# A change to a kernel

A Trainium2 kernel in Tile for eight cores. Each change is traced through the code before it is run; then its result is given, and at the end why.

## The inputs

From the reference program:

~~~python
kernel_name = 'mk_xattn_ffn_d2_seqx_r8_87a907'
~~~

The reference program's inputs, by name, type and shape, before any split over the cores:

~~~text
x: bfloat16 [16, 128, 128]
ctx_1024: bfloat16 [16, 128, 128]
L0_xattn_Wq: bfloat16 [128, 128]
L0_xattn_bq: bfloat16 [128]
L0_xattn_Wk: bfloat16 [128, 128]
L0_xattn_bk: bfloat16 [128]
L0_xattn_Wv: bfloat16 [128, 128]
L0_xattn_bv: bfloat16 [128]
L0_xattn_Wo: bfloat16 [128, 128]
L0_xattn_bo: bfloat16 [128]
L0_ffn_gate_w: bfloat16 [128, 8]
L0_ffn_gate_b: bfloat16 [8]
L0_ffn_w1: bfloat16 [8, 128, 512]
L0_ffn_b1: bfloat16 [8, 512]
L0_ffn_w2: bfloat16 [8, 512, 128]
L0_ffn_b2: bfloat16 [8, 128]
L0_ffn_ws1: bfloat16 [128, 512]
L0_ffn_bs1: bfloat16 [512]
L0_ffn_ws2: bfloat16 [512, 128]
L0_ffn_bs2: bfloat16 [128]
L1_xattn_Wq: bfloat16 [128, 1024]
L1_xattn_Wk: bfloat16 [128, 1024]
L1_xattn_Wv: bfloat16 [128, 1024]
L1_xattn_Wo: bfloat16 [1024, 128]
L1_xattn_bo: bfloat16 [128]
L1_ffn_Wg: bfloat16 [8, 128]
L1_ffn_W1: bfloat16 [8, 352, 128]
L1_ffn_W2: bfloat16 [8, 352, 128]
L1_ffn_W3: bfloat16 [8, 128, 352]
~~~

## The kernel

This version passes the check below. Lines that stand in the diff are not repeated here, as marked.

~~~python
from contextlib import ExitStack
from concourse import mybir
_B = ("core_a", "core_b", "hbm")
def input_shard_spec():
    return {
        "x": (_B, None, None),
        "ctx_1024": (_B, None, None),
        "L1_ffn_W1": (_B, None, None),
        "L1_ffn_W2": (_B, None, None),
        "L1_ffn_W3": (_B, None, None),
    }
def kernel(tc, ins, outs):
    nc = tc.nc
    dt = mybir.dt
    f32, f16, bf16 = dt.float32, dt.float16, dt.bfloat16
    AF = mybir.ActivationFunctionType
    ALU = mybir.AluOpType
    X, XY = mybir.AxisListType.X, mybir.AxisListType.XY
    PE, DVE, ACT, POOL, SP = nc.tensor, nc.vector, nc.scalar, nc.gpsimd, nc.sync
    with ExitStack() as es:
        cp = es.enter_context(tc.sbuf_pool(name="const", bufs=1))
        wp = es.enter_context(tc.sbuf_pool(name="work", bufs=2))
        pp = es.enter_context(tc.psum_pool(name="psum", bufs=1))
        def C(shape, d, name):
            return cp.tile(shape, d, name=name)
        def ps(name, b, d=f32):
            return pp.tile([128, 512 if d == f32 else 1024], d, name=name, tag=f"bank{b}", bufs=4)
        x_bf = C([128, 2, 128], bf16, "x_bf")
        ctx_bf = C([128, 2, 128], bf16, "ctx_bf")
        wq0 = C([128, 128], bf16, "wq0")
        wk0 = C([128, 128], bf16, "wk0")
        wv0 = C([128, 128], bf16, "wv0")
        wo0 = C([128, 128], bf16, "wo0")
        w1 = C([128, 9, 512], bf16, "w1")
        w2 = C([128, 9, 4, 128], bf16, "w2")
        wq1 = C([128, 1024], bf16, "wq1")
        wk1 = C([128, 1024], bf16, "wk1")
# ... lines 38 to 43 stand in the diff
        e3 = C([128, 352], bf16, "e3")
# ... lines 45 to 58 stand in the diff
        idh = C([128, 128], f16, "idh")
        nid = C([128, 128], bf16, "nid")
        sel = C([128, 16, 4, 8], bf16, "sel")
# ... lines 62 to 118 stand in the diff
            pw = ps("pwk", 1)
            PE.matmul(pw[:], lhsT=wk0[:], rhs=selv, start=True, stop=True)
            DVE.tensor_copy(wkT[:], pw[:])
            pc = ps("pc", 1, bf16)
# ... lines 123 to 182 stand in the diff
                    wta[:].rearrange("p e a f -> p e (a f)"),
                    wtm[:].rearrange("p a f -> p (a f)"),
                    remote_sem=recv,
# ... lines 186 to 215 stand in the diff
            DVE.bn_aggr(out=mv[:], in_=st[:])
            ve = W([128, 1], f32, name + "ve")
# ... lines 218 to 286 stand in the diff
                PE.matmul(po[:, k * 9 : k * 9 + 9], lhsT=pT[:, i, :], rhs=vaug[:, b, k, :], start=True, stop=True)
            po3 = po[:, 0:144].rearrange("p (s d) -> p s d", s=16)
            r = W([128, 16], f32, "a0r")
            DVE.reciprocal(r[:], po3[:, :, 8])
            o = W([128, 128], f32, "a0on")
            DVE.tensor_tensor(
                out=o[:].rearrange("p (g j d) -> p j g d", g=4, j=4),
                in0=po3[:, :, 0:8].rearrange("p (j g) d -> p j g d", j=4),
# ... lines 295 to 345 stand in the diff
                    ph[:].rearrange("p (c t) -> p c t", c=4),
                    lhsT=V[:],
                    rhs=idb[:, 32 + 4 * e : 36 + 4 * e].unsqueeze(2).to_broadcast([128, 4, 128]),
                    start=True,
                    stop=False,
                )
                for c in range(4):
                    PE.matmul(
                        ph[:, c * 128 : (c + 1) * 128], lhsT=w1[:, e, c * 128 : (c + 1) * 128], rhs=hTh[:], start=False, stop=c == 3
                    )
# ... lines 356 to 390 stand in the diff
                for i in range(4):
# ... lines 392 to 400 stand in the diff
                    for i in range(4):
                        n = half * 8 + r_ * 4 + i
                        assert slots[n] == (r_, half * 4 + i)
                        PE.matmul(
                            po[:, i * 65 : i * 65 + 65], lhsT=pT[:, n, :], rhs=v1[:, b, 2 * (half * 4 + i) + r_, :], start=True, stop=True
                        )
                    po3 = po[:, 0:260].rearrange("p (c d) -> p c d", c=4)
                    r = W([128, 4], f32, "a1r")
                    DVE.reciprocal(r[:], po3[:, :, 64])
# ... lines 410 to 496 stand in the diff
                cc.remote_dma_broadcast_einops(every[b][:], xo[b][:], remote_sem=cc.sems[b], repeat="R p f -> S p R f")
                cc.wait_inc(cc.sems[b], 16, acquire=[every[b][:]])
                SP.dma_start(out=ov[b], in_=every[b][:])
~~~

## The check

Each version is built for the chip and then run in the instruction-level simulator with its race detector on. The run must end, and the outputs must be finite and agree with the reference within bounds. A version can fail by a data race, a semaphore race, a deadlock, NaN or inf, wrong values, a read of memory that it has not written, or a refusal by the build. The simulator fills memory that was never written with NaN and refuses most reads of bytes that still belong to an earlier tile. Tile gives a tile its slot at its first write; tiles of one tag take their slots in the order in which the code first writes them, while other ready work may be reordered; a deadlock over slots is found when the kernel is built.

## Change 1, to the kernel above

~~~diff
--- before.py
+++ after.py
@@ -38,6 +38,7 @@
         wv1 = C([128, 1024], bf16, "wv1")
         wo1 = C([128, 8, 128], bf16, "wo1")
         gw = C([128, 8], bf16, "gw")
+        VA = C([128, 128], bf16, "VA")
         V = C([128, 128], bf16, "V")
         e1 = C([128, 3, 128], bf16, "e1")
         e2 = C([128, 3, 128], bf16, "e2")
@@ -45,14 +46,6 @@
         bqk = C([128, 2], bf16, "bqk")
         row = lambda k: ins[k][:].rearrange("(o d) -> o d", o=1)
         col = lambda k: ins[k][:].rearrange("(d o) -> d o", o=1)
-        SP.dma_start(out=x_bf[:], in_=ins["x"][:].rearrange("b t d -> t b d"))
-        ACT.dma_start(out=wq0[:], in_=ins["L0_xattn_Wq"][:])
-        SP.dma_start(out=ctx_bf[:], in_=ins["ctx_1024"][:].rearrange("b t d -> t b d"))
-        ACT.dma_start(out=wk0[:], in_=ins["L0_xattn_Wk"][:])
-        SP.dma_start(out=bqk[:, 0:1], in_=col("L0_xattn_bq"))
-        ACT.dma_start(out=bqk[:, 1:2], in_=col("L0_xattn_bk"))
-        SP.dma_start(out=wv0[:], in_=ins["L0_xattn_Wv"][:])
-        ACT.dma_start(out=wo0[:], in_=ins["L0_xattn_Wo"][:])
         ones = C([128, 128], f32, "ones")
         id32 = C([128, 128], f32, "id32")
         idb = C([128, 128], bf16, "idb")
@@ -62,57 +55,72 @@
         msk = C([128, 4], f32, "msk")
         nhalf = C([128, 1], f32, "nhalf")
         bpad = C([128, 512], bf16, "bpad")
-        POOL.memset(V[:], 0.0)
+        vaug = C([128, 2, 16, 9], f16, "vaug")
+        wtm = C([128, 3, 384], bf16, "wtm")
+        wta = C([128, 8, 3, 384], bf16, "wta")
+        v1 = C([128, 2, 16, 65], f16, "v1")
+        marr = [[C([128, 128], bf16, f"marr{i}{h}") for h in range(2)] for i in range(4)]
+        carr = [C([128, 128], f16, f"carr{i}") for i in range(2)]
+        selv = sel[:].rearrange("p a k d -> p (a k d)")
+        SP.dma_start(out=x_bf[:], in_=ins["x"][:].rearrange("b t d -> t b d"))
+        ACT.dma_start(out=wq0[:], in_=ins["L0_xattn_Wq"][:])
+        SP.dma_start(out=ctx_bf[:], in_=ins["ctx_1024"][:].rearrange("b t d -> t b d"))
+        ACT.dma_start(out=wk0[:], in_=ins["L0_xattn_Wk"][:])
         DVE.memset(ones[:], 1.0)
         DVE.memset(nhalf[:], -0.5)
+        DVE.memset(sel[:], 0.0)
         POOL.affine_select(
             out=id32[:], in_=ones[:], pattern=[[-1, 128]], compare_op=ALU.is_equal, fill=0.0, base=0, channel_multiplier=1
         )
-        DVE.memset(sel[:], 0.0)
         DVE.memset(bpad[:], 0.0)
-        DVE.tensor_copy(idb[:], id32[:])
-        DVE.tensor_copy(
-            sel[:, :, 0:3, :],
-            idb[:].rearrange("p (a d) -> p a d", d=8).unsqueeze(2).to_broadcast([128, 16, 3, 8]),
-        )
-        DVE.tensor_copy(idh[:], id32[:])
-        DVE.tensor_scalar(nid[:], id32[:], -1.0, None, op0=ALU.mult)
-        DVE.tensor_reduce(
-            out=msk[:], in_=id32[:].rearrange("p (j k d) -> p k j d", j=4, k=4), axis=XY, op=ALU.add, negate=True
-        )
-        selv = sel[:].rearrange("p a k d -> p (a k d)")
-        POOL.dma_start(out=V[2:3, :], in_=row("L0_xattn_bv"))
-        POOL.dma_start(out=V[3:4, :], in_=row("L0_xattn_bo"))
-        POOL.dma_start(out=V[6:7, 0:8], in_=row("L0_ffn_gate_b"))
-        POOL.dma_start(out=V[32:64, :], in_=ins["L0_ffn_b1"][:].rearrange("e (c p) -> (e c) p", c=4))
-        POOL.dma_start(out=V[64:68, :], in_=ins["L0_ffn_bs1"][:].rearrange("(c p) -> c p", c=4))
-        POOL.dma_start(out=V[4:5, :], in_=row("L0_ffn_bs2"))
-        POOL.dma_start(out=V[8:16, :], in_=ins["L0_ffn_b2"][:])
-        POOL.dma_start(out=V[5:6, :], in_=row("L1_xattn_bo"))
-        POOL.dma_start(out=V[16:24, :], in_=ins["L1_ffn_Wg"][:])
-        SP.dma_start(out=gw[:], in_=ins["L0_ffn_gate_w"][:])
+        DVE.memset(VA[:], 0.0)
+        POOL.memset(V[:], 0.0)
+        SP.dma_start(out=bqk[:, 0:1], in_=col("L0_xattn_bq"))
+        SP.dma_start(out=bqk[:, 1:2], in_=col("L0_xattn_bk"))
+        SP.dma_start(out=wv0[:], in_=ins["L0_xattn_Wv"][:])
+        SP.dma_start(out=wo0[:], in_=ins["L0_xattn_Wo"][:])
+        SP.dma_start(out=VA[2:3, :], in_=row("L0_xattn_bv"))
+        SP.dma_start(out=VA[3:4, :], in_=row("L0_xattn_bo"))
+        SP.dma_start(out=wk1[:], in_=ins["L1_xattn_Wk"][:])
+        SP.dma_start(out=wv1[:], in_=ins["L1_xattn_Wv"][:])
         SP.dma_start(out=e1[:, 0:2, :], in_=ins["L1_ffn_W1"][0, 0:256, :].rearrange("(c p) d -> p c d", c=2))
         SP.dma_start(out=e1[0:96, 2, :], in_=ins["L1_ffn_W1"][0, 256:352, :])
         SP.dma_start(out=e2[:, 0:2, :], in_=ins["L1_ffn_W2"][0, 0:256, :].rearrange("(c p) d -> p c d", c=2))
         SP.dma_start(out=e2[0:96, 2, :], in_=ins["L1_ffn_W2"][0, 256:352, :])
         SP.dma_start(out=e3[:], in_=ins["L1_ffn_W3"][0])
+        SP.dma_start(out=w1[:, 8, :], in_=ins["L0_ffn_ws1"][:])
+        SP.dma_start(out=w2[:, 8], in_=ins["L0_ffn_ws2"][:].rearrange("(c p) d -> p c d", c=4))
         for e0, e1_ in ((0, 2), (2, 5), (5, 8)):
             SP.dma_start(out=w1[:, e0:e1_, :], in_=ins["L0_ffn_w1"][e0:e1_].rearrange("e d h -> d e h"))
             SP.dma_start(out=w2[:, e0:e1_], in_=ins["L0_ffn_w2"][e0:e1_].rearrange("e (c p) d -> p e c d", c=4))
-        SP.dma_start(out=w1[:, 8, :], in_=ins["L0_ffn_ws1"][:])
-        SP.dma_start(out=w2[:, 8], in_=ins["L0_ffn_ws2"][:].rearrange("(c p) d -> p c d", c=4))
-        SP.dma_start(out=wk1[:], in_=ins["L1_xattn_Wk"][:])
-        SP.dma_start(out=wv1[:], in_=ins["L1_xattn_Wv"][:])
         SP.dma_start(out=wq1[:], in_=ins["L1_xattn_Wq"][:])
         SP.dma_start(out=wo1[:], in_=ins["L1_xattn_Wo"][:].rearrange("(c p) d -> p c d", c=8))
         def rowsel(i, n):
             return idb[:, i : i + 1].to_broadcast([128, n])
-        wqT = C([128, 512], f32, "wqT")
+        wqT = C([128, 512], bf16, "wqT")
         wkT = C([128, 512], bf16, "wkT")
         wvT = C([128, 128], bf16, "wvT")
         woT = C([128, 128], f32, "woT")
         ctxT = C([128, 2, 128], bf16, "ctxT")
-        def prep():
+        kaug = C([128, 4, 256], f16, "kaug")
+        khi = C([128, 4, 256], f16, "khi")
+        wg = C([128, 8], f32, "wg")
+        gwf = C([128, 8], f32, "gwf")
+        k1 = C([128, 2, 8, 128], f16, "k1")
+        warm = C([128, 1], f32, "warm")
+        def consts():
+            ACT.activation(warm[:], nhalf[:], AF.Exp)
+            DVE.tensor_copy(idb[:], id32[:])
+            DVE.tensor_copy(
+                sel[:, :, 0:3, :],
+                idb[:].rearrange("p (a d) -> p a d", d=8).unsqueeze(2).to_broadcast([128, 16, 3, 8]),
+            )
+            DVE.tensor_reduce(
+                out=msk[:], in_=id32[:].rearrange("p (j k d) -> p k j d", j=4, k=4), axis=XY, op=ALU.add, negate=True
+            )
+            DVE.tensor_copy(idh[:], id32[:])
+            DVE.tensor_scalar(nid[:], id32[:], -1.0, None, op0=ALU.mult)
+        def prep_q():
             pw = ps("pwq", 0)
             PE.matmul(pw[:], lhsT=wq0[:], rhs=selv, start=True, stop=True)
             ACT.copy(wqT[:], pw[:])
@@ -123,60 +131,67 @@
             for b in range(2):
                 PE.transpose(pc[:, b * 128 : (b + 1) * 128], ctx_bf[:, b, :], idb[:])
             DVE.tensor_copy(ctxT[:], pc[:, 0:256].rearrange("p (b t) -> p b t", b=2))
+        def prep_b():
             pb = ps("pb", 0)
             PE.matmul(pb[0:2, :], lhsT=bqk[:], rhs=selv, start=True, stop=True)
-            DVE.tensor_copy(bpad[0:2, :], pb[0:2, :])
+            ACT.copy(bpad[0:2, :], pb[0:2, :])
+        def pool_late():
+            for m in marr[0] + marr[1]:
+                POOL.memset(m[:], 0.0)
+            POOL.memset(vaug[:], 1.0)
+            POOL.dma_start(out=gw[:], in_=ins["L0_ffn_gate_w"][:])
+            POOL.dma_start(out=V[6:7, 0:8], in_=row("L0_ffn_gate_b"))
+            POOL.dma_start(out=V[32:64, :], in_=ins["L0_ffn_b1"][:].rearrange("e (c p) -> (e c) p", c=4))
+            POOL.dma_start(out=V[64:68, :], in_=ins["L0_ffn_bs1"][:].rearrange("(c p) -> c p", c=4))
+            POOL.dma_start(out=V[4:5, :], in_=row("L0_ffn_bs2"))
+            POOL.dma_start(out=V[8:16, :], in_=ins["L0_ffn_b2"][:])
+            POOL.dma_start(out=V[5:6, :], in_=row("L1_xattn_bo"))
+            POOL.dma_start(out=V[16:24, :], in_=ins["L1_ffn_Wg"][:])
+            POOL.memset(v1[:], 1.0)
+            POOL.memset(wtm[:], 0.0)
+            for m in carr:
+                POOL.memset(m[:], 0.0)
+                POOL.memset(m[:, 4:5], 1.0)
+        def k0(gg):
+            pk = ps("pk", gg)
+            for k in range(2):
+                g = 2 * gg + k
+                o = pk[:, k * 256 : (k + 1) * 256]
+                PE.matmul(o, lhsT=wkT[:, g * 128 : (g + 1) * 128], rhs=ctxT[:].rearrange("p b t -> p (b t)"), start=True, stop=False)
+                PE.matmul(o, lhsT=bpad[:, g * 128 : (g + 1) * 128], rhs=rowsel(1, 256), start=False, stop=True)
+            pk3 = pk[:].rearrange("p (g t) -> p g t", g=2)
+            sl = slice(2 * gg, 2 * gg + 2)
+            ACT.copy(khi[:, sl, :], pk3)
+            DVE.scalar_tensor_tensor(out=kaug[:, sl, :], in0=khi[:, sl, :], scalar=msk[:, 2:3], in1=pk3, op0=ALU.mult, op1=ALU.add)
+        def wvo():
             pw2 = ps("pw2", 1)
             PE.matmul(pw2[:, 0:128], lhsT=wv0[:], rhs=idb[:], start=True, stop=True)
             PE.matmul(pw2[:, 128:256], lhsT=wo0[:], rhs=idb[:], start=True, stop=True)
             ACT.copy(wvT[:], pw2[:, 0:128])
             ACT.copy(woT[:], pw2[:, 128:256])
-        kaug = C([128, 4, 256], f16, "kaug")
-        khi = C([128, 4, 256], f16, "khi")
-        vaug = C([128, 2, 16, 9], f16, "vaug")
-        POOL.memset(vaug[:], 1.0)
-        def kv0():
-            for gg in range(2):
-                pk = ps("pk", gg)
-                for k in range(2):
-                    g = 2 * gg + k
-                    o = pk[:, k * 256 : (k + 1) * 256]
-                    PE.matmul(o, lhsT=wkT[:, g * 128 : (g + 1) * 128], rhs=ctxT[:].rearrange("p b t -> p (b t)"), start=True, stop=False)
-                    PE.matmul(o, lhsT=bpad[:, g * 128 : (g + 1) * 128], rhs=rowsel(1, 256), start=False, stop=True)
-                pk3 = pk[:].rearrange("p (g t) -> p g t", g=2)
-                sl = slice(2 * gg, 2 * gg + 2)
-                ACT.copy(khi[:, sl, :], pk3)
-                DVE.scalar_tensor_tensor(out=kaug[:, sl, :], in0=khi[:, sl, :], scalar=msk[:, 2:3], in1=pk3, op0=ALU.mult, op1=ALU.add)
+        def v0():
             for b in range(2):
                 pv0 = ps("pv0", b)
                 PE.matmul(pv0[:, 0:128], lhsT=ctxT[:, b, :], rhs=wvT[:], start=True, stop=False)
-                PE.matmul(pv0[:, 0:128], lhsT=rowsel(2, 128), rhs=V[:], start=False, stop=True)
+                PE.matmul(pv0[:, 0:128], lhsT=rowsel(2, 128), rhs=VA[:], start=False, stop=True)
                 ACT.copy(
                     vaug[:, b].rearrange("p (j g) d -> p j g d", j=4)[:, :, :, 0:8],
                     pv0[:, 0:128].rearrange("p (g j d) -> p j g d", g=4, j=4),
                 )
-        wg = C([128, 8], f32, "wg")
-        gwf = C([128, 8], f32, "gwf")
-        wtm = C([128, 3, 384], bf16, "wtm")
-        wta = C([128, 8, 3, 384], bf16, "wta")
-        POOL.memset(wtm[:], 0.0)
-        def experts():
-            pv = ps("pv", 0, bf16)
-            PE.transpose(pv[:, 0:128], V[:], idb[:])
-            DVE.tensor_copy(wg[:], pv[:, 16:24])
-            DVE.tensor_copy(gwf[:], gw[:])
+        def experts(b):
             for a, e in enumerate((e1, e2)):
-                pt = ps("pte", a, bf16)
+                pt = ps("pte", b, bf16)
                 for c in range(3):
                     n = 128 if c < 2 else 96
                     PE.transpose(pt[:, c * 128 : c * 128 + n], e[0:n, c, :], idb[0:n, 0:n])
                 ACT.copy(wtm[:, a, 0:352], pt[:, 0:352])
-            pt = ps("pte", 0, bf16)
+            pt = ps("pte", b, bf16)
             for c in range(3):
                 n = 128 if c < 2 else 96
                 PE.transpose(pt[0:n, c * 128 : (c + 1) * 128], e3[:, c * 128 : c * 128 + n], idb[:])
             ACT.copy(wtm[:, 2, 0:256], pt[:, 0:256])
             ACT.copy(wtm[0:96, 2, 256:384], pt[0:96, 256:384])
+        def share():
             with tc.collective(replica_groups=[list(range(8))], shared_outs=[wta[:]], sems=1) as cc:
                 (recv,) = cc.sems
                 cc.remote_dma_broadcast_einops(
@@ -186,30 +201,23 @@
                     repeat="R p f -> S p R f",
                 )
                 cc.wait_inc(recv, 16, acquire=[wta[:]])
-        k1 = C([128, 2, 8, 128], f16, "k1")
-        v1 = C([128, 2, 16, 65], f16, "v1")
-        POOL.memset(v1[:], 1.0)
-        def kv1():
-            for b in range(2):
-                for hf in range(2):
-                    p = ps("pk1", b)
-                    for i in range(4):
-                        c = hf * 4 + i
-                        PE.matmul(p[:, i * 128 : (i + 1) * 128], lhsT=wk1[:, c * 128 : (c + 1) * 128], rhs=ctxT[:, b, :], start=True, stop=True)
-                    ACT.copy(k1[:, b, hf * 4 : hf * 4 + 4], p[:].rearrange("p (c t) -> p c t", c=4))
-                    p = ps("pv1", b)
-                    PE.matmul(p[:], lhsT=ctxT[:, b, :], rhs=wv1[:, hf * 512 : (hf + 1) * 512], start=True, stop=True)
-                    ACT.copy(v1[:, b, hf * 8 : hf * 8 + 8, 0:64], p[:].rearrange("p (h d) -> p h d", h=8))
-        marr = [C([128, 128], bf16, f"marr{i}") for i in range(4)]
-        for m in marr:
-            POOL.memset(m[:], 0.0)
-        carr = [C([128, 128], f16, f"carr{i}") for i in range(2)]
-        for m in carr:
-            POOL.memset(m[:], 0.0)
-            POOL.memset(m[:, 4:5], 1.0)
+        def wgs():
+            pv = ps("pv", 0, bf16)
+            PE.transpose(pv[:, 0:128], V[:], idb[:])
+            DVE.tensor_copy(wg[:], pv[:, 16:24])
+            DVE.tensor_copy(gwf[:], gw[:])
+        def kv1(b, hf):
+            p = ps("pk1", b)
+            for i in range(4):
+                c = hf * 4 + i
+                PE.matmul(p[:, i * 128 : (i + 1) * 128], lhsT=wk1[:, c * 128 : (c + 1) * 128], rhs=ctxT[:, b, :], start=True, stop=True)
+            ACT.copy(k1[:, b, hf * 4 : hf * 4 + 4], p[:].rearrange("p (c t) -> p c t", c=4))
+            p = ps("pv1", b)
+            PE.matmul(p[:], lhsT=ctxT[:, b, :], rhs=wv1[:, hf * 512 : (hf + 1) * 512], start=True, stop=True)
+            ACT.copy(v1[:, b, hf * 8 : hf * 8 + 8, 0:64], p[:].rearrange("p (h d) -> p h d", h=8))
         def W(shape, d, name):
             return wp.tile(shape, d, name=name)
-        def layernorm(xin, d, name):
+        def ln_stats(xin, name):
             st = W([128, 6], f32, name + "st")
             DVE.bn_stats(out=st[:], in_=xin)
             mv = W([128, 2], f32, name + "mv")
@@ -218,69 +226,92 @@
             POOL.tensor_scalar(ve[:], mv[:, 1:2], 1e-5, None, op0=ALU.add)
             rs = W([128, 1], f32, name + "rs")
             POOL.tensor_tensor(out=rs[:], in0=ve[:], in1=nhalf[:], op=ALU.pow)
+            return mv, rs
+        def ln_apply(xin, mv, rs, d, name):
             h = W([128, 128], d, name + "h")
             DVE.tensor_scalar(h[:], xin, mv[:, 0:1], rs[:, 0:1], op0=ALU.subtract, op1=ALU.mult)
             return h
-        def attn_weights(name, qa, ka, b, layer, m, scale):
+        def attn_weights(name, qa, ka, b, layer, ms, scale, res):
             rows = 32 if layer == 0 else 64
             pT = W([128, 16, 128], f16, name + "pT")
             if layer == 0:
                 bk = [(j, [(g, 36 * j + g) for g in range(4)]) for j in range(4)]
             else:
                 bk = [(n % 2, [(c, 64 * (n % 2) + c) for c in range(4 * (n // 2), 4 * (n // 2) + 4)]) for n in range(4)]
-            for n0 in range(0, 4, 2):
+            def smax(h):
                 ss = [ps(name + "s", b) for _ in range(2)]
                 for i in range(4):
                     for n in range(2):
-                        t, hs = bk[n0 + n]
+                        t, hs = bk[2 * h + n]
                         sl = slice(t * rows, (t + 1) * rows)
                         PE.matmul(ss[n][:, i * 128 : (i + 1) * 128], lhsT=qa[sl, hs[i][0], :], rhs=ka(sl, hs[i][0]), start=True, stop=True)
                 for n in range(2):
-                    mc = bk[n0 + n][1][0][1]
+                    mc = bk[2 * h + n][1][0][1]
                     DVE.tensor_reduce(
-                        out=m[:, mc : mc + 4], in_=ss[n][:].rearrange("p (g t) -> p g t", g=4), axis=X, op=ALU.max
+                        out=ms[h][:, mc : mc + 4], in_=ss[n][:].rearrange("p (g t) -> p g t", g=4), axis=X, op=ALU.max
                     )
-            pm = ps(name + "pm", b, bf16)
-            PE.transpose(pm[:, 0:128], m[:], idb[:])
-            mT = W([128, 128], bf16, name + "mT")
-            ACT.copy(mT[:], pm[:, 0:128])
-            slots = []
-            for n0 in range(0, 4, 2):
+            def sexp(h):
+                pm = ps(name + "pm", b, bf16)
+                PE.transpose(pm[:, 0:128], ms[h][:], idb[:])
+                mT = W([128, 128], bf16, name + "mT")
+                ACT.copy(mT[:], pm[:, 0:128])
                 ss = [ps(name + "st", b) for _ in range(2)]
                 for i in range(4):
                     for n in range(2):
-                        t, hs = bk[n0 + n]
+                        t, hs = bk[2 * h + n]
+                        sl = slice(t * rows, (t + 1) * rows)
+                        PE.matmul(ss[n][:, i * 128 : (i + 1) * 128], lhsT=ka(sl, hs[i][0]), rhs=qa[sl, hs[i][0], :], start=True, stop=False)
                         g, mc = hs[i]
-                        sl = slice(t * rows, (t + 1) * rows)
-                        o = ss[n][:, i * 128 : (i + 1) * 128]
-                        PE.matmul(o, lhsT=ka(sl, g), rhs=qa[sl, g, :], start=True, stop=False)
-                        PE.matmul(o, lhsT=nid[sl, mc : mc + 1].to_broadcast([rows, 128]), rhs=mT[sl, :], start=False, stop=True)
+                        PE.matmul(
+                            ss[n][:, i * 128 : (i + 1) * 128],
+                            lhsT=nid[sl, mc : mc + 1].to_broadcast([rows, 128]),
+                            rhs=mT[sl, :],
+                            start=False,
+                            stop=True,
+                        )
                 for n in range(2):
-                    ACT.activation(
-                        pT[:, 4 * (n0 + n) : 4 * (n0 + n) + 4, :], ss[n][:].rearrange("p (h t) -> p h t", h=4), AF.Exp, scale=scale
-                    )
-                    slots += [(bk[n0 + n][0], g) for g, _ in bk[n0 + n][1]]
-            return pT, slots
-        xs = [None, None]
-        def attn0(b):
-            h = layernorm(x_bf[:, b, :], f32, "a0")
+                    k = 4 * (2 * h + n)
+                    ACT.activation(pT[:, k : k + 4, :], ss[n][:].rearrange("p (h t) -> p h t", h=4), AF.Exp, scale=scale)
+            smax(0)
+            yield name + "max0"
+            smax(1)
+            yield name + "max1"
+            sexp(0)
+            yield name + "exp0"
+            sexp(1)
+            yield name + "exp1"
+            res["pT"] = pT
+            res["slots"] = [(t, g) for t, hs in bk for g, _ in hs]
+        def attn0(b, st):
+            mv, rs = ln_stats(x_bf[:, b, :], "a0")
+            yield "a0ln"
+            h = ln_apply(x_bf[:, b, :], mv, rs, f32, "a0")
+            yield "a0h"
             p = ps("a0t", b)
             PE.transpose(p[:, 0:128], h[:], id32[:])
-            hT = W([128, 128], f32, "a0hT")
-            ACT.copy(hT[:], p[:, 0:128])
+            hhi = W([128, 128], bf16, "a0hhi")
+            ACT.copy(hhi[:], p[:, 0:128])
+            hlo = W([128, 128], bf16, "a0hlo")
+            DVE.tensor_tensor(out=hlo[:], in0=p[:, 0:128], in1=hhi[:], op=ALU.subtract)
+            yield "a0t"
             pq = ps("a0q", b)
             for g in range(4):
                 o = pq[:, g * 128 : (g + 1) * 128]
-                PE.matmul(o, lhsT=wqT[:, g * 128 : (g + 1) * 128], rhs=hT[:], start=True, stop=False)
+                w = wqT[:, g * 128 : (g + 1) * 128]
+                PE.matmul(o, lhsT=w, rhs=hhi[:], start=True, stop=False)
+                PE.matmul(o, lhsT=w, rhs=hlo[:], start=False, stop=False)
                 PE.matmul(o, lhsT=bpad[:, g * 128 : (g + 1) * 128], rhs=rowsel(0, 128), start=False, stop=True)
             pq3 = pq[:].rearrange("p (g t) -> p g t", g=4)
             qhi = W([128, 4, 128], f16, "a0qhi")
             ACT.copy(qhi[:], pq3)
             qa = W([128, 4, 128], f16, "a0qa")
             DVE.scalar_tensor_tensor(out=qa[:], in0=qhi[:], scalar=msk[:, 1:2], in1=pq3, op0=ALU.mult, op1=ALU.add)
-            pT, slots = attn_weights(
-                "a0", qa, lambda sl, g: kaug[sl, g, b * 128 : (b + 1) * 128], b, 0, marr[b], 1.0 / 8.0**0.5
+            yield "a0q"
+            res = {}
+            yield from attn_weights(
+                "a0", qa, lambda sl, g: kaug[sl, g, b * 128 : (b + 1) * 128], b, 0, marr[b], 1.0 / 8.0**0.5, res
             )
+            pT, slots = res["pT"], res["slots"]
             po = ps("a0o", b)
             for i, (j, g) in enumerate(slots):
                 k = 4 * j + g
@@ -295,51 +326,31 @@
                 in1=r[:].rearrange("p (j g) -> p j g", j=4).unsqueeze(3).to_broadcast([128, 4, 4, 8]),
                 op=ALU.mult,
             )
+            yield "a0o"
             p = ps("a0ot", b)
             PE.transpose(p[:, 0:128], o[:], id32[:])
             oT = W([128, 128], f32, "a0oT")
             ACT.copy(oT[:], p[:, 0:128])
             p = ps("a0y", b)
-            PE.matmul(p[:, 0:128], lhsT=oT[:], rhs=woT[:], start=True, stop=False)
-            PE.matmul(p[:, 0:128], lhsT=rowsel(3, 128), rhs=V[:], start=False, stop=True)
+            PE.matmul(p[:, 0:128], lhsT=rowsel(3, 128), rhs=VA[:], start=True, stop=False)
+            yield "a0ot"
+            PE.matmul(p[:, 0:128], lhsT=oT[:], rhs=woT[:], start=False, stop=True)
             xn = W([128, 128], f32, "x1")
             DVE.tensor_tensor(out=xn[:], in0=p[:, 0:128], in1=x_bf[:, b, :], op=ALU.add)
-            xs[b] = xn
-        def ffn0(b):
-            x1 = xs[b]
-            h = layernorm(x1[:], f32, "f0")
+            st["x"] = xn
+            st["ln"] = ln_stats(xn[:], "f0")
+            yield "x1"
+        def ffn0(b, st):
+            x1 = st["x"]
+            h = ln_apply(x1[:], *st["ln"], f32, "f0")
             p = ps("f0t", b)
             PE.transpose(p[:, 0:128], h[:], id32[:])
             hTh = W([128, 128], f16, "f0hTh")
             ACT.copy(hTh[:], p[:, 0:128])
             hT = W([128, 128], f32, "f0hT")
             DVE.tensor_copy(hT[:], p[:, 0:128])
-            pg = ps("f0g", b)
-            PE.matmul(pg[:, 0:8], lhsT=hT[:], rhs=gwf[:], start=True, stop=False)
-            PE.matmul(pg[:, 0:8], lhsT=rowsel(6, 128), rhs=V[:, 0:8], start=False, stop=True)
-            lg = W([128, 8], f32, "f0lg")
-            DVE.tensor_copy(lg[:], pg[:, 0:8])
-            m8 = W([128, 8], f32, "f0m8")
-            DVE.max(m8[:], lg[:])
-            dd = W([128, 1], f32, "f0d")
-            POOL.tensor_tensor(out=dd[:], in0=m8[:, 0:1], in1=m8[:, 1:2], op=ALU.subtract)
-            th = W([128, 1], f32, "f0th")
-            ACT.activation(th[:], dd[:], AF.Tanh, scale=0.5)
-            u = W([128, 1], f32, "f0u")
-            POOL.tensor_scalar(u[:], th[:], -0.5, 0.5, op0=ALU.mult, op1=ALU.add)
-            ca = W([128, 8], f32, "f0ca")
-            POOL.tensor_scalar(ca[:], lg[:], m8[:, 1:2], u[:, 0:1], op0=ALU.is_ge, op1=ALU.mult)
-            cb = W([128, 8], f32, "f0cb")
-            POOL.tensor_scalar(cb[:], lg[:], m8[:, 0:1], th[:, 0:1], op0=ALU.is_ge, op1=ALU.mult)
-            comb = W([128, 8], f32, "f0comb")
-            POOL.tensor_tensor(out=comb[:], in0=ca[:], in1=cb[:], op=ALU.add)
-            POOL.tensor_copy(carr[b][:, 8:16], comb[:])
-            pc = ps("f0ct", b, f16)
-            PE.transpose(pc[:, 0:128], carr[b][:], idh[:])
-            cT = W([128, 128], f16, "f0cT")
-            DVE.tensor_copy(cT[:], pc[:, 0:128])
+            yield "f0t"
             acc = ps("f0acc", b)
-            PE.matmul(acc[:, 0:128], lhsT=cT[:], rhs=V[:], start=True, stop=False)
             def hidden(e):
                 ph = ps("f0h", b)
                 PE.matmul(
@@ -356,35 +367,97 @@
                 a = wp.tile([128, 4, 128], f16, name="f0a", bufs=4)
                 ACT.activation(a[:], ph[:].rearrange("p (c t) -> p c t", c=4), AF.Gelu)
                 return a
-            for q in range(2):
-                py = ps("f0y", b)
+            g = {}
+            def gate1():
+                pg = ps("f0y", b)
+                PE.matmul(pg[:, 0:8], lhsT=hT[:], rhs=gwf[:], start=True, stop=False)
+                PE.matmul(pg[:, 0:8], lhsT=rowsel(6, 128), rhs=V[:, 0:8], start=False, stop=True)
+                lg = W([128, 8], f32, "f0lg")
+                DVE.tensor_copy(lg[:], pg[:, 0:8])
+                m8 = W([128, 8], f32, "f0m8")
+                DVE.max(m8[:], lg[:])
+                dd = W([128, 1], f32, "f0d")
+                POOL.tensor_tensor(out=dd[:], in0=m8[:, 0:1], in1=m8[:, 1:2], op=ALU.subtract)
+                g["lg"], g["m8"], g["dd"] = lg, m8, dd
+            def gate2():
+                lg, m8, dd = g["lg"], g["m8"], g["dd"]
+                th = W([128, 1], f32, "f0th")
+                ACT.activation(th[:], dd[:], AF.Tanh, scale=0.5)
+                u = W([128, 1], f32, "f0u")
+                POOL.tensor_scalar(u[:], th[:], -0.5, 0.5, op0=ALU.mult, op1=ALU.add)
+                ca = W([128, 8], f32, "f0ca")
+                POOL.tensor_scalar(ca[:], lg[:], m8[:, 1:2], u[:, 0:1], op0=ALU.is_ge, op1=ALU.mult)
+                cb = W([128, 8], f32, "f0cb")
+                POOL.tensor_scalar(cb[:], lg[:], m8[:, 0:1], th[:, 0:1], op0=ALU.is_ge, op1=ALU.mult)
+                comb = W([128, 8], f32, "f0comb")
+                POOL.tensor_tensor(out=comb[:], in0=ca[:], in1=cb[:], op=ALU.add)
+                POOL.tensor_copy(carr[b][:, 8:16], comb[:])
+                g["comb"] = comb
+            def gate3():
+                pc = ps("f0y", b, f16)
+                PE.transpose(pc[:, 0:128], carr[b][:], idh[:])
+                cT = W([128, 128], f16, "f0cT")
+                DVE.tensor_copy(cT[:], pc[:, 0:128])
+                g["cT"] = cT
+            order = [8] + list(range(8))
+            py = None
+            prev = None
+            zs = []
+            def second(e, a):
+                nonlocal py
+                if e == 8:
+                    for c in range(4):
+                        PE.matmul(acc[:, 0:128], lhsT=a[:, c, :], rhs=w2[:, 8, c, :], start=c == 0, stop=False)
+                    return
+                k = e % 4
+                if k == 0:
+                    py = ps("f0y", b)
+                for c in range(4):
+                    PE.matmul(py[:, k * 128 : (k + 1) * 128], lhsT=a[:, c, :], rhs=w2[:, e, c, :], start=c == 0, stop=c == 3)
+                if k == 3:
+                    z = W([128, 4, 128], f16, "f0z")
+                    DVE.tensor_tensor(
+                        out=z[:],
+                        in0=py[:].rearrange("p (e d) -> p e d", e=4),
+                        in1=g["comb"][:, e - 3 : e + 1].unsqueeze(2).to_broadcast([128, 4, 128]),
+                        op=ALU.mult,
+                    )
+                    zs.append(z)
+            def addz(last):
+                z = zs.pop()
                 for k in range(4):
-                    e = 4 * q + k
-                    a = hidden(e)
-                    for c in range(4):
-                        PE.matmul(py[:, k * 128 : (k + 1) * 128], lhsT=a[:, c, :], rhs=w2[:, e, c, :], start=c == 0, stop=c == 3)
-                z = W([128, 4, 128], f16, "f0z")
-                DVE.tensor_tensor(
-                    out=z[:],
-                    in0=py[:].rearrange("p (e d) -> p e d", e=4),
-                    in1=comb[:, 4 * q : 4 * q + 4].unsqueeze(2).to_broadcast([128, 4, 128]),
-                    op=ALU.mult,
-                )
-                for k in range(4):
-                    PE.matmul(acc[:, 0:128], lhsT=idh[:], rhs=z[:, k, :], start=False, stop=False)
-            a = hidden(8)
-            for c in range(4):
-                PE.matmul(acc[:, 0:128], lhsT=a[:, c, :], rhs=w2[:, 8, c, :], start=False, stop=c == 3)
+                    PE.matmul(acc[:, 0:128], lhsT=idh[:], rhs=z[:, k, :], start=False, stop=last and k == 3)
+            for i, e in enumerate(order):
+                a = hidden(e)
+                if i == 1:
+                    gate1()
+                if i == 2:
+                    gate2()
+                if prev is not None:
+                    second(*prev)
+                    if i == 3:
+                        gate3()
+                    if i == 6:
+                        PE.matmul(acc[:, 0:128], lhsT=g["cT"][:], rhs=V[:], start=False, stop=False)
+                        addz(False)
+                prev = (e, a)
+                yield f"f0e{i}"
+            second(*prev)
+            yield "f0y"
+            addz(True)
             x2 = W([128, 128], f32, "x2")
             DVE.tensor_tensor(out=x2[:], in0=acc[:, 0:128], in1=x1[:], op=ALU.add)
-            xs[b] = x2
-        def attn1(b):
-            x2 = xs[b]
-            h = layernorm(x2[:], f16, "a1")
+            st["x"] = x2
+            st["ln"] = ln_stats(x2[:], "a1")
+            yield "x2"
+        def attn1(b, st):
+            x2 = st["x"]
+            h = ln_apply(x2[:], *st["ln"], f16, "a1")
             p = ps("a1t", b, f16)
             PE.transpose(p[:, 0:128], h[:], idh[:])
             hT = W([128, 128], f16, "a1hT")
             DVE.tensor_copy(hT[:], p[:, 0:128])
+            yield "a1t"
             q = W([128, 8, 128], f16, "a1qa")
             for hf in range(2):
                 pq = ps("a1q", b)
@@ -392,9 +465,13 @@
                     c = hf * 4 + i
                     PE.matmul(pq[:, i * 128 : (i + 1) * 128], lhsT=wq1[:, c * 128 : (c + 1) * 128], rhs=hT[:], start=True, stop=True)
                 ACT.copy(q[:, hf * 4 : hf * 4 + 4, :], pq[:].rearrange("p (c t) -> p c t", c=4))
-            pT, slots = attn_weights("a1", q, lambda sl, g: k1[sl, b, g, :], b, 1, marr[2 + b], 0.125)
+            yield "a1q"
+            res = {}
+            yield from attn_weights("a1", q, lambda sl, g: k1[sl, b, g, :], b, 1, marr[2 + b], 0.125, res)
+            pT, slots = res["pT"], res["slots"]
             oT = W([128, 8, 128], f16, "a1oT")
-            for half in range(2):
+            os_ = []
+            def pv(half):
                 o = W([128, 4, 2, 64], f16, "a1on")
                 for r_ in range(2):
                     po = ps("a1o", b)
@@ -410,87 +487,157 @@
                     DVE.tensor_tensor(
                         out=o[:, :, r_, :], in0=po3[:, :, 0:64], in1=r[:].unsqueeze(2).to_broadcast([128, 4, 64]), op=ALU.mult
                     )
+                os_.append(o)
+            def ot(half):
+                o = os_[half]
                 pt_ = ps("a1ot", b, f16)
                 for c in range(4):
                     PE.transpose(pt_[:, c * 128 : (c + 1) * 128], o[:, c].rearrange("p r d -> p (r d)"), idh[:])
                 ACT.copy(oT[:, half * 4 : half * 4 + 4, :], pt_[:, 0:512].rearrange("p (c t) -> p c t", c=4))
+            pv(0)
+            yield "a1pv0"
+            pv(1)
+            ot(0)
+            yield "a1pv1"
             py = ps("a1y", b)
             PE.matmul(py[:, 0:128], lhsT=rowsel(5, 128), rhs=V[:], start=True, stop=False)
-            for c in range(8):
+            for c in range(4):
+                PE.matmul(py[:, 0:128], lhsT=oT[:, c, :], rhs=wo1[:, c, :], start=False, stop=False)
+            ot(1)
+            yield "a1y"
+            for c in range(4, 8):
                 PE.matmul(py[:, 0:128], lhsT=oT[:, c, :], rhs=wo1[:, c, :], start=False, stop=c == 7)
             x3 = W([128, 128], f32, "x3")
             DVE.tensor_tensor(out=x3[:], in0=py[:, 0:128], in1=x2[:], op=ALU.add)
-            xs[b] = x3
+            st["x"] = x3
+            st["ln"] = ln_stats(x3[:], "f1")
+            yield "x3"
         every = [C([128, 8, 128], bf16, f"every{b}") for b in range(2)]
         xo = [C([128, 128], bf16, f"xo{b}") for b in range(2)]
-        def ffn1(b):
-            x3 = xs[b]
-            h = layernorm(x3[:], f32, "f1")
+        def ffn1(b, st):
+            x3 = st["x"]
+            h = ln_apply(x3[:], *st["ln"], f32, "f1")
             p = ps("f1t", b)
             PE.transpose(p[:, 0:128], h[:], id32[:])
             hTh = W([128, 128], f16, "f1hTh")
             ACT.copy(hTh[:], p[:, 0:128])
             hT = W([128, 128], f32, "f1hT")
             DVE.tensor_copy(hT[:], p[:, 0:128])
-            pg = ps("f1g", b)
-            PE.matmul(pg[:, 0:8], lhsT=hT[:], rhs=wg[:], start=True, stop=True)
-            sc = W([128, 8], f32, "f1sc")
-            DVE.tensor_copy(sc[:], pg[:, 0:8])
-            m8 = W([128, 8], f32, "f1m8")
-            DVE.max(m8[:], sc[:])
+            yield "f1t"
             w = W([128, 8], f32, "f1w")
-            DVE.scalar_tensor_tensor(out=w[:], in0=sc[:], scalar=m8[:, 1:2], in1=sc[:], op0=ALU.is_ge, op1=ALU.mult)
-            acc = ps("f1acc", b)
-            for q in range(2):
-                for k in range(4):
-                    e = 4 * q + k
-                    pa = ps("f1ga", b)
-                    pu = ps("f1up", b)
-                    for mi, pp_ in ((0, pa), (1, pu)):
-                        for c in range(3):
-                            PE.matmul(
-                                pp_[:, c * 128 : (c + 1) * 128],
-                                lhsT=wta[:, e, mi, c * 128 : (c + 1) * 128],
-                                rhs=hTh[:],
-                                start=True,
-                                stop=True,
-                            )
-                    sg = wp.tile([128, 384], bf16, name="f1sg", bufs=4)
-                    ACT.activation(sg[:], pa[:, 0:384], AF.Silu)
-                    a = wp.tile([128, 384], bf16, name="f1a", bufs=4)
-                    DVE.tensor_tensor(out=a[:], in0=pu[:, 0:384], in1=sg[:], op=ALU.mult)
-                    if k == 0:
-                        py = ps("f1y", b)
+            def gate():
+                pg = ps("f1g", b)
+                PE.matmul(pg[:, 0:8], lhsT=hT[:], rhs=wg[:], start=True, stop=True)
+                sc = W([128, 8], f32, "f1sc")
+                DVE.tensor_copy(sc[:], pg[:, 0:8])
+                m8 = W([128, 8], f32, "f1m8")
+                DVE.max(m8[:], sc[:])
+                DVE.scalar_tensor_tensor(out=w[:], in0=sc[:], scalar=m8[:, 1:2], in1=sc[:], op0=ALU.is_ge, op1=ALU.mult)
+            def first(e):
+                pa = ps("f1ga", b)
+                pu = ps("f1up", b)
+                for mi, pp_ in ((0, pa), (1, pu)):
                     for c in range(3):
                         PE.matmul(
-                            py[:, k * 128 : (k + 1) * 128],
-                            lhsT=a[:, c * 128 : (c + 1) * 128],
-                            rhs=wta[:, e, 2, c * 128 : (c + 1) * 128],
-                            start=c == 0,
-                            stop=c == 2,
+                            pp_[:, c * 128 : (c + 1) * 128],
+                            lhsT=wta[:, e, mi, c * 128 : (c + 1) * 128],
+                            rhs=hTh[:],
+                            start=True,
+                            stop=True,
                         )
-                z = W([128, 4, 128], bf16, "f1z")
-                DVE.tensor_tensor(
-                    out=z[:],
-                    in0=py[:].rearrange("p (e d) -> p e d", e=4),
-                    in1=w[:, 4 * q : 4 * q + 4].unsqueeze(2).to_broadcast([128, 4, 128]),
-                    op=ALU.mult,
-                )
+                sg = wp.tile([128, 384], bf16, name="f1sg", bufs=4)
+                ACT.activation(sg[:], pa[:, 0:384], AF.Silu)
+                a = wp.tile([128, 384], bf16, name="f1a", bufs=4)
+                DVE.tensor_tensor(out=a[:], in0=pu[:, 0:384], in1=sg[:], op=ALU.mult)
+                return a
+            acc = None
+            py = None
+            zs = []
+            def second(e, a):
+                nonlocal py
+                k = e % 4
+                if k == 0:
+                    py = ps("f1y", b)
+                for c in range(3):
+                    PE.matmul(
+                        py[:, k * 128 : (k + 1) * 128],
+                        lhsT=a[:, c * 128 : (c + 1) * 128],
+                        rhs=wta[:, e, 2, c * 128 : (c + 1) * 128],
+                        start=c == 0,
+                        stop=c == 2,
+                    )
+                if k == 3:
+                    z = W([128, 4, 128], bf16, "f1z")
+                    DVE.tensor_tensor(
+                        out=z[:],
+                        in0=py[:].rearrange("p (e d) -> p e d", e=4),
+                        in1=w[:, e - 3 : e + 1].unsqueeze(2).to_broadcast([128, 4, 128]),
+                        op=ALU.mult,
+                    )
+                    zs.append(z)
+            def addz(q):
+                z = zs.pop()
                 for k in range(4):
                     PE.matmul(acc[:, 0:128], lhsT=idb[:], rhs=z[:, k, :], start=q == 0 and k == 0, stop=q == 1 and k == 3)
+            prev = None
+            for e in range(8):
+                a = first(e)
+                if e == 0:
+                    gate()
+                if prev is not None:
+                    second(*prev)
+                    if e == 5:
+                        acc = ps("f1acc", b)
+                        addz(0)
+                prev = (e, a)
+                yield f"f1e{e}"
+            second(*prev)
+            yield "f1y"
+            addz(1)
             DVE.tensor_tensor(out=xo[b][:], in0=acc[:, 0:128], in1=x3[:], op=ALU.add)
-        prep()
-        kv0()
-        attn0(0)
-        attn0(1)
-        experts()
-        ffn0(0)
-        kv1()
-        ffn0(1)
-        attn1(0)
-        attn1(1)
-        ffn1(0)
-        ffn1(1)
+            yield "xo"
+        def stream(b):
+            st = {}
+            yield from attn0(b, st)
+            yield from ffn0(b, st)
+            yield from attn1(b, st)
+            yield from ffn1(b, st)
+        def late_pool():
+            for m in marr[2] + marr[3]:
+                POOL.memset(m[:], 0.0)
+        after = {
+            (0, "a0ln"): [lambda: None],
+            (1, "a0ln"): [prep_q, pool_late],
+            (1, "a0h"): [prep_b],
+            (0, "a0q"): [lambda: k0(0)],
+            (1, "a0q"): [lambda: k0(1), wvo],
+            (0, "a0max1"): [lambda: kv1(0, 0), v0],
+            (1, "a0max1"): [lambda: kv1(1, 0), lambda: kv1(1, 1), late_pool],
+            (1, "a0exp1"): [wgs],
+            (0, "f0e8"): [],
+            (1, "a0o"): [lambda: experts(1), share],
+            (1, "a0ot"): [lambda: kv1(0, 1)],
+        }
+        after = {k: list(v) for k, v in after.items()}
+        with tc.manual_schedule(engines={mybir.EngineType.PE, mybir.EngineType.Activation, mybir.EngineType.DVE, mybir.EngineType.Pool}):
+            consts()
+            gens = [stream(0), stream(1)]
+            LAG = 1
+            alive = [True, True]
+            i = 0
+            while any(alive):
+                for b in range(2):
+                    if not alive[b] or (b == 1 and i < LAG):
+                        continue
+                    try:
+                        lab = next(gens[b])
+                    except StopIteration:
+                        alive[b] = False
+                        continue
+                    for f in after.pop((b, lab), []):
+                        f()
+                i += 1
+            assert not after, after
         ov = outs[0][:].rearrange("(r b) t d -> b t r d", b=2)
         with tc.collective(replica_groups=[list(range(8))], shared_outs=[every[0][:], every[1][:]], sems=2) as cc:
             for b in range(2):
~~~

### Trace

1. The diff, hunk by hunk.
   - Adds constant `VA` [128,128] bf16.
   - Moves eight input loads below the tile declarations, and regroups loads and memsets. Rows 2 and 3 of the bias matrix now go to `VA`.
   - Doubles `marr` to 4x2 tiles and makes `wqT` bf16.
   - Splits `prep`, `kv0`, `experts` and `kv1` into `prep_q`, `prep_b`, `k0(gg)`, `wvo`, `v0`, `experts(b)`, `share`, `wgs`, `kv1(b, hf)`, and moves top-level code into `consts` and `pool_late`.
   - Splits layernorm into `ln_stats` and `ln_apply`.
   - Turns `attn_weights`, `attn0`, `ffn0`, `attn1` and `ffn1` into generators. The maxima go to `ms[h]`, and the layer-0 query uses `hhi` plus `hlo`.
   - Replaces the gate PSUM names by `f0y`, defers `addz`, and splits `pv` and `ot`.
   - The driver interleaves two streams with `LAG = 1`, uses the `after` table, and wraps `consts()` and both streams in `tc.manual_schedule` for PE, ACT, DVE and Pool.

2. `VA`: do all its read bytes exist? `DVE.memset(VA[:], 0.0)` covers the tile, then DMAs write rows 2 and 3. `v0` and the `a0y` matmul select rows 2 and 3 through `rowsel`. `V` keeps rows 4, 5, 6, 8:24 and 32:68, read by `rowsel(5, ...)`, `rowsel(6, ...)`, the `g["cT"]` matmul, `wgs` and `hidden`. `POOL.memset(V[:], 0.0)` precedes them. Closed by those memsets.

3. Is the split query legal? `hhi` is an ACT copy of PSUM to bf16. `hlo` is a DVE subtract with one PSUM input and one SBUF input, and the Trainium skill's PSUM page allows a VectorE instruction at most one tensor input from PSUM. `wqT`, `hhi`, `hlo` and `bpad` are all bf16. Closed.

4. `marr`: `pool_late` clears `marr[0] + marr[1]`, `late_pool` clears the other two. In layer 0, h=0 writes columns 36j+g for j=0,1, that is 0..3 and 36..39. The transpose reads all 128 columns, the rest being zeros. Closed by the memsets.

5. PSUM slots, four per tag. In `ffn0` the long holders are `acc` (first write in trip 1, kept to the end) and `py` (trips 2 to 5, then 6 to the end). Trip 3 adds `ph` and the gate3 tile: four tiles, and `ph` has its last reader, the Gelu, already traced. In `ffn1`, trip 6 has `acc`, `py`, `pa` and `pu`: four. Each tile beyond that waits only on readers already issued. No cycle there.

6. SBUF rotation of two slots shared by both streams: `a1on`. Stream 0 writes half 0, then half 1 followed by `ot(0)`. Only afterwards does stream 1 write its half 0, so the slot's last reader is already issued. `f0a` has four slots; each stream holds two (current and `prev`). Closed.

7. The driver's trips, by hand. At i=0 only stream 0 advances, to `a0ln`.
   - i=1: stream 0 `a0h`; stream 1 `a0ln`, which calls `prep_q` and `pool_late`.
   - i=2: stream 0 `a0t`; stream 1 `a0h`, which calls `prep_b`.
   - i=3: stream 0 `a0q`, which calls `k0(0)`; stream 1 `a0t`.
   - i=4: stream 0 advances to `a0max0`; then stream 1 reaches `a0q`, which calls `k0(1)` and `wvo`.
   - i=5: stream 0 `a0max1`, which calls `kv1(0, 0)` and `v0`.
   Does `a0q` of stream 0 have `wqT` and `bpad`? `prep_q` at i=1 and `prep_b` at i=2 come earlier. Closed for the query.

8. Who writes `kaug` before its first read? `k0(gg)` writes `kaug[:, sl, :]` with `sl = slice(2 * gg, 2 * gg + 2)`. So `k0(0)` covers groups 0 and 1 at i=3, and `k0(1)` covers groups 2 and 3 at the end of i=4.
   The step from `a0q` to `a0max0` runs `smax(0)` before the yield. There `bk[0]` is `(0, [(0,0), (1,1), (2,2), (3,3)])`, so for layer 0 the index j selects the 32 partitions and `hs[i][0]` is the group.
   The loop `for i in range(4)` issues `rhs=ka(sl, hs[i][0])`, that is `kaug[sl, 0, 0:128]`, then groups 1, 2 and 3.
   At i=2 of that inner loop the matmul reads `kaug[0:32, 2, 0:128]`, and at i=3 group 3.

9. Does another line write groups 2 and 3 earlier? No memset of `kaug` is printed among the added ones; it is declared in `C` and written only by the `scalar_tensor_tensor` in `k0`. The old `kv0` ran both `gg` values before `attn0(0)`, and that order has gone. Could dependency tracking hold the matmul for `k0(1)`? Dependencies follow the traced order: the read is traced first, so the later write waits for the read, not the reverse. PE is also in manual order here, with `k0(1)`'s own matmuls behind those reads. Stream 1 is not affected, since its `a0max0` comes at i=5.

10. The consequence. `kaug` sits in a pool with `bufs=1` under its own name, and those bytes have had no writer. The score matmul reads unwritten memory, filled with NaN. The read itself is the first fault.

11. Remaining places. `v0` at i=5 finds `wvT` from `wvo` at i=4 and `vaug` from `pool_late`. Stream 0 uses `vaug` at i=8. `kv1(0, 1)` at i=10 precedes `attn1`. `experts(1)` and `share` at i=9 precede `ffn1`. Every key in `after` is a label that is yielded, including `f0e8` from nine trips, so the closing assert holds.

12. Weighing: space growth is small, and operands and slots close. The read of `kaug` groups 2 and 3 by stream 0's `smax(0)`, traced one call before `k0(1)`, is certain on every schedule. The forecast is a read of never-written memory.

Verdict before the run: it reads memory that it has not written, or goes out of bounds (chance of passing: 4 in 100).

### Result

The version read memory that it had not written, or went out of bounds.

~~~text
concourse.bass_interp.WorkerFailure: Worker process crashed during simulation: 1 (exit code 1), 2 (exit code 1), 3 (exit code 1), 4 (exit code 1), 5 (exit code 1), 6 (exit code 1), 7 (exit code 1), 8 (exit code 1)
Worker 1 raised RuntimeError: Attempt to read data for sbuf tensor kaug_184 (id: 53) accessed memory that's uninitialized
(The other workers' errors are in this exception's `raised`, and on stderr.)
~~~

## Trying a fix

Step 8 found it: kaug_184 in the message is `kaug`, whose groups 2 and 3 `smax(0)` of stream 0 reads at i=4, one call before `k0(1)`. The repair must trace `k0(1)` earlier; the (0, "a0q") entry does so after `prep_q` and `prep_b`.

~~~diff
--- before.py
+++ after.py
@@ -610,6 +610,6 @@
             (1, "a0ln"): [prep_q, pool_late],
             (1, "a0h"): [prep_b],
-            (0, "a0q"): [lambda: k0(0)],
-            (1, "a0q"): [lambda: k0(1), wvo],
+            (0, "a0q"): [lambda: k0(0), lambda: k0(1)],
+            (1, "a0q"): [wvo],
             (0, "a0max1"): [lambda: kv1(0, 0), v0],
             (1, "a0max1"): [lambda: kv1(1, 0), lambda: kv1(1, 1), late_pool],
~~~

Both halves of `kaug` are written at i=3, before any score matmul. `wkT`, `ctxT`, `bpad` and `msk` exist by then. The tile `pk` of `k0(1)` is the third in bank1, after `pwk` and `pc`, so it gets a free slot; no space is added. `wvo` still precedes `v0`. The risk is a fault the crash hid, in the `share` collective under manual order or in the values; the other first uses follow their writers. Chance of passing: 82 in 100.

The patched version passed the check.

The pass confirms that writing both halves of `kaug` at i=3, before the first score matmul, cures the read. It does not test another order, and the patched version was not run on a chip. The patch gives up only the placement of `k0(1)` behind stream 1's `a0q`: its instructions now stand ahead of that stream's `a0t` and `a0q` work in the manual order. An entry `(1, "a0t"): [lambda: k0(1)]` would also trace `k0(1)` before the read, and behind stream 1's `a0t` work; that order was not run.

## Why change 1 failed

A dependency follows traced order, so a write traced after a read waits for it and cannot supply it. In the earlier passing kernel, `kv0()` ran both groups before `attn0(0)`.

A chip would multiply whatever bytes lie there, so the maxima that stream 0's `smax(0)` takes for groups 2 and 3 would rest on stale data. `sexp` reads `kaug` after `k0(1)`, so its softmax would suffer only through the wrong shift (not run).

The trace in hindsight. The forecast before the run was right. Steps 8 and 9 decided it and hold: the call order at i=3 and i=4, and the loop over groups 0 to 3.

Step 5 holds. In `ffn0`, counting its own trips, `second(*prev)` runs one trip late and returns early for expert 8 at i=1, where `acc` is first written. The first `py` therefore begins at i=2 with expert 0 and is filled with expert 3 at i=5; the second begins at i=6. At i=3 `acc`, `py`, `ph` and the gate3 tile make four, and each stream uses its own tag.

The patched version settles the doubts about slots at the build, and those about `VA` and the remaining call order in the simulator.

To carry over. When a producer split into parts is interleaved with generator streams, compare, for each part, the place in the traced order that writes it with the first place where any stream reads it, running the reader's inner index over all parts. The number of the trip is not enough: here the read and `k0(1)` both fall in i=4, and the order of the calls within that trip decides.
